# Rebalancing layer-norm statistics between the Vector and Pool engines, restructuring the prologue, and splitting the last routing group

A Trainium2 kernel in raw Bass, reviewed for correctness before it was run.

## The reference

~~~python
import numpy as np
import jax
import jax.numpy as jnp
def _softmax(x, axis=-1):
    return jax.nn.softmax(x, axis=axis)
def _gelu(x):
    return jax.nn.gelu(x, approximate=True)
def _silu(x):
    return jax.nn.silu(x)
def _sigmoid(x):
    return jax.nn.sigmoid(x)
def _layernorm(x, axis=-1, eps=1e-05):
    m = jnp.mean(x, axis=axis, keepdims=True)
    v = jnp.var(x, axis=axis, keepdims=True)
    return (x - m) / jnp.sqrt(v + eps)
def _scatter_add(tgt, idx, src, axis=0):
    return tgt.at[idx].add(src)
def _segment_sum(src, seg, n):
    return jax.ops.segment_sum(src, seg, n)
kernel_name = 'mk_seq_preln_d1_jaxref_r8_c82277'
def setup_inputs(seed: int=0):
    np.random.seed(seed)
    _w = jnp.asarray
    def _L0_attn_setup():
        import jax, jax.numpy as jnp
        import numpy as np
        D_ATT_IN = 128
        NUM_HEADS = 16
        D_Q = 64
        D_V = 64
        D_MODEL = 128
        def _trunc_normal(key, shape, std):
            return jax.random.truncated_normal(key, -3.0, 3.0, shape, dtype=jnp.float32) * std
        key = jax.random.key(seed)
        k_x, k_q, k_k, k_v, k_o = jax.random.split(key, 5)
        def init_w(k, out_f, in_f):
            s = np.sqrt(2.0 / (in_f + out_f))
            return _trunc_normal(k, (out_f, in_f), s)
        return {'in_features': jax.random.normal(k_x, (4, 256, D_ATT_IN), dtype=jnp.float32), 'w_q': init_w(k_q, NUM_HEADS * D_Q, D_ATT_IN), 'w_k': init_w(k_k, NUM_HEADS * D_Q, D_ATT_IN), 'w_v': init_w(k_v, NUM_HEADS * D_V, D_ATT_IN), 'w_o': init_w(k_o, D_MODEL, NUM_HEADS * D_V)}
    _L0_attn_in = _L0_attn_setup()
    def _L0_ffn_setup():
        import jax, jax.numpy as jnp
        import numpy as np
        E, K, D, H = (8, 2, 128, 256)
        B, S = (1, 128)
        def _grouped_swiglu(x_sorted, counts, w1, w2, w3):
            if hasattr(jax.lax, 'ragged_dot'):
                gs = counts.astype(jnp.int32)
                h = jax.nn.silu(jax.lax.ragged_dot(x_sorted, w1, gs)) * jax.lax.ragged_dot(x_sorted, w3, gs)
                return jax.lax.ragged_dot(h, w2, gs)
            pos = jnp.arange(x_sorted.shape[0])
            eid = jnp.searchsorted(jnp.cumsum(counts), pos, side='right')
            out = jnp.zeros((x_sorted.shape[0], w2.shape[-1]), x_sorted.dtype)
            for e in range(w1.shape[0]):
                xm = jnp.where((eid == e)[:, None], x_sorted, 0.0)
                he = jax.nn.silu(xm @ w1[e]) * (xm @ w3[e])
                out = out + he @ w2[e]
            return out
        key = jax.random.key(seed)
        k0, k1, k2, k3, k4 = jax.random.split(key, 5)
        sD = 1.0 / np.sqrt(D)
        sH = 1.0 / np.sqrt(H)
        return {'hidden_states': jax.random.normal(k0, (B, S, D), jnp.float32), 'gate_w': jax.random.normal(k1, (E, D), jnp.float32) * sD, 'w1': jax.random.normal(k2, (E, D, H), jnp.float32) * sD, 'w2': jax.random.normal(k3, (E, H, D), jnp.float32) * sH, 'w3': jax.random.normal(k4, (E, D, H), jnp.float32) * sD}
    _L0_ffn_in = _L0_ffn_setup()
    _d = {'L0_attn_in_features': _L0_attn_in['in_features'], 'L0_attn_w_q': _L0_attn_in['w_q'], 'L0_attn_w_k': _L0_attn_in['w_k'], 'L0_attn_w_v': _L0_attn_in['w_v'], 'L0_attn_w_o': _L0_attn_in['w_o'], 'L0_ffn_gate_w': _L0_ffn_in['gate_w'], 'L0_ffn_w1': _L0_ffn_in['w1'], 'L0_ffn_w2': _L0_ffn_in['w2'], 'L0_ffn_w3': _L0_ffn_in['w3']}
    _x0 = _d['L0_attn_in_features']
    _d['L0_attn_in_features'] = jax.random.normal(jax.random.fold_in(jax.random.key(seed), 1), (4, 1024, 128), dtype=_x0.dtype)
    del _x0
    return _d
def reference(L0_attn_in_features, L0_attn_w_q, L0_attn_w_k, L0_attn_w_v, L0_attn_w_o, L0_ffn_gate_w, L0_ffn_w1, L0_ffn_w2, L0_ffn_w3):
    def _L0_attn_ref(in_features, w_q, w_k, w_v, w_o):
        import jax, jax.numpy as jnp
        import numpy as np
        D_ATT_IN = 128
        NUM_HEADS = 16
        D_Q = 64
        D_V = 64
        D_MODEL = 128
        def _trunc_normal(key, shape, std):
            return jax.random.truncated_normal(key, -3.0, 3.0, shape, dtype=jnp.float32) * std
        q = jnp.einsum('oi,bsi->bso', w_q, in_features)
        k = jnp.einsum('oi,bsi->bso', w_k, in_features)
        v = jnp.einsum('oi,bsi->bso', w_v, in_features)
        s = in_features.shape[-2]
        scores = jnp.einsum('bqd,bkd->bqk', q, k) / jnp.sqrt(jnp.asarray(k.shape[-1], q.dtype))
        causal = jnp.tril(jnp.ones((s, s), dtype=bool))
        scores = jnp.where(causal[None, :, :], scores, -jnp.inf)
        att = jax.nn.softmax(scores, axis=-1)
        ctx = jnp.einsum('bqk,bkd->bqd', att, v)
        return jnp.einsum('oi,bsi->bso', w_o, ctx)
    def _L0_ffn_ref(hidden_states, gate_w, w1, w2, w3):
        import jax, jax.numpy as jnp
        import numpy as np
        E, K, D, H = (8, 2, 128, 256)
        B, S = (1, 128)
        def _grouped_swiglu(x_sorted, counts, w1, w2, w3):
            if hasattr(jax.lax, 'ragged_dot'):
                gs = counts.astype(jnp.int32)
                h = jax.nn.silu(jax.lax.ragged_dot(x_sorted, w1, gs)) * jax.lax.ragged_dot(x_sorted, w3, gs)
                return jax.lax.ragged_dot(h, w2, gs)
            pos = jnp.arange(x_sorted.shape[0])
            eid = jnp.searchsorted(jnp.cumsum(counts), pos, side='right')
            out = jnp.zeros((x_sorted.shape[0], w2.shape[-1]), x_sorted.dtype)
            for e in range(w1.shape[0]):
                xm = jnp.where((eid == e)[:, None], x_sorted, 0.0)
                he = jax.nn.silu(xm @ w1[e]) * (xm @ w3[e])
                out = out + he @ w2[e]
            return out
        x = hidden_states.reshape(-1, D)
        N = x.shape[0]
        scores = jax.nn.softmax(x @ gate_w.T, axis=-1)
        top_scores, sel = jax.lax.top_k(scores, K)
        sel_flat = sel.T.reshape(-1)
        scores_flat = top_scores.T.reshape(-1)
        order = jnp.argsort(sel_flat, stable=True)
        tok_sorted = order % N
        scores_sorted = scores_flat[order]
        counts = jnp.bincount(sel_flat, length=E)
        x_sorted = x[tok_sorted]
        y = _grouped_swiglu(x_sorted, counts, w1, w2, w3)
        weighted = y * scores_sorted[:, None]
        out = jnp.zeros((N, D), x.dtype).at[tok_sorted].add(weighted)
        return out.reshape(hidden_states.shape)
    x = L0_attn_in_features
    x = x + _L0_attn_ref(_layernorm(x, axis=-1), L0_attn_w_q, L0_attn_w_k, L0_attn_w_v, L0_attn_w_o)
    x = x + _L0_ffn_ref(_layernorm(x, axis=-1), L0_ffn_gate_w, L0_ffn_w1, L0_ffn_w2, L0_ffn_w3)
    return x
_drawn_inputs = setup_inputs
def setup_inputs(seed=0):
    import zlib
    import numpy as np
    out = dict(_drawn_inputs(seed))
    spreads = {}
    factors = {}
    for name, (base, spread) in spreads.items():
        noise = np.random.default_rng([zlib.crc32(name.encode()), seed]).standard_normal(out[name].shape)
        drawn = base * np.exp(spread * noise) if base else spread * noise
        out[name] = jnp.asarray(drawn.astype(out[name].dtype))
    for name, factor in factors.items():
        out[name] = (out[name] * factor).astype(out[name].dtype)
    return out
~~~

## The kernel before

This version passed the check below.

Parts that the change does not touch are left out, as marked.

~~~python
from contextlib import ExitStack
import numpy as np
import concourse.bass as bass
from concourse import mybir
P = 128
B, S, D = 4, 1024, 128
E, H, K = 8, 256, 2
F_ATT = 1024
EPS = 1e-5
N_TOK = B * S
QT = S // P
PAIR = 2
NU = PAIR * QT
N_TILES = B * QT
FC = F_ATT // P
GROUPS = [(a, 4) for a in range(0, N_TILES - 8, 4)] + [(N_TILES - 8, 8)]
MOST = max(n for _, n in GROUPS)
NG = len(GROUPS)
HEAD, NEXT = 2, 4
ROWS_RING = 16
GROUPS_OF = {a + n: gr for gr, (a, n) in enumerate(GROUPS) for n in range(GROUPS[gr][1])}
ROW = D + 4
COL_DEST, COL_W = D, D + 1
STRETCH = N_TOK + P
LANES = 8
OUT_LANES = 2 * LANES
MOST_TILES = (K * N_TOK + E * (P - 1)) // P
NT = -(-MOST_TILES // LANES) * LANES
SPARE = NT - K * N_TOK // P
HALF = 4
ROWS_HALF = K * P * sum(n for _, n in GROUPS[:HALF + 1])
NT0 = (ROWS_HALF - E * (P - 1)) // P // LANES * LANES
LISTS = [(0, NT0), (NT0, NT)]
N_PARTS = 5
M0 = NT0 // LANES
XS_ROWS = E * STRETCH + SPARE * P
YB_ROWS = K * N_TOK + (E + SPARE) * P
MASK = -3.0e38
IN_RANGE = "counts add up to K * N_TOK, and the expert number of a list entry is clamped to E - 1"
PARTS = 2
WIDE = H // P * D
UP = PARTS * 2 * H // WIDE
LIST0 = 4
XT_LEAD, TV_LEAD, S_LEAD = 3, 2, 1
STAT1_LEAD, NORM1_LEAD, STAT1_GROUP = 9, 4, 4
PV_LAG, X1_LAG, NORM2_LAG, X2T_LAG, L_LAG, TOP_LAG = 1, 2, 3, 4, 5, 6
ROUTE_LAG, RANK_LAG, PLACE_LAG = 6, 7, 8
def build(nc, x, w_q, w_k, w_v, w_o, gate_w, w1, w2, w3, out):
    f32, bf16 = mybir.dt.float32, mybir.dt.bfloat16
    f32r = mybir.dt.float32r
    i32, u32 = mybir.dt.int32, mybir.dt.uint32
    ALU, ACT, AX = mybir.AluOpType, mybir.ActivationFunctionType, mybir.AxisListType
    ds = bass.ds
    xs = nc.dram_tensor("expert_rows", (XS_ROWS, ROW), f32, kind="Internal").ap()
    yb = nc.dram_tensor("choice_rows", (YB_ROWS, D), f32, kind="Internal").ap()
    ctx = ExitStack()
    with ctx:
        def sb(name, shape, dt=f32):
            return ctx.enter_context(nc.sbuf_tensor(name, shape, dt))
        def pb(name):
            return ctx.enter_context(nc.psum_tensor(name, [P, 512], f32))
        def sem(name):
            return ctx.enter_context(nc.semaphore(name))
        X = sb("X", [P, N_TILES, D])
        W13 = sb("W13", [P, E * PARTS * 2 * H], f32r)
        W13e = W13[:, :].rearrange("p (e s h) -> p e s h", e=E, s=PARTS)
        w2_sb = sb("w2_sb", [P, E * H // P * D])
        A_sb, M_sb = sb("A_sb", [P, P]), sb("M_sb", [P, P])
        gw_sb, gwT = sb("gw_sb", [E, D]), sb("gwT", [P, E])
        identf, identb = sb("identf", [P, P]), sb("identb", [P, P], bf16)
        maskb = sb("maskb", [P, P], bf16)
        before = sb("before", [P, P], bf16)
        onesb = sb("onesb", [P, P], bf16)
        halves = sb("halves", [P, STAT1_GROUP])
        iota8 = sb("iota8", [P, E])
        stretch0 = sb("stretch0", [P, E])
        dests = sb("dests", [P, B // PAIR, PAIR, QT, K])
        xn = sb("xn", [P, 4, D])
        XX = sb("XX", [P, N_TILES + 4, P])
        TL = sb("TL", [P, N_TILES + L_LAG + TV_LEAD, 2 * P + E])
        first = (NU + L_LAG + TV_LEAD) * (2 * P + E)
        TLf = TL[:, :, :].rearrange("p t c -> p (t c)")
        wq_sb, wk_sb, wo_sb, wv_sb = (TLf[:, first + n * F_ATT:first + (n + 1) * F_ATT] for n in range(4))
        wq_sb, wk_sb, wv_sb = (w.rearrange("p (c d) -> p c d", c=FC) for w in (wq_sb, wk_sb, wv_sb))
        Pr = sb("Pr", [P, 2, S])
        PT = sb("PT", [P, 2, S])
        woT = PT[:, 0, 0:FC * P].rearrange("p (c q) -> p c q", c=FC)
        negmax, rowsum, rinv = (sb(n, [P, N_TILES]) for n in ("negmax", "rowsum", "rinv"))
        bn1, bn2 = sb("bn1", [P, N_TILES, 6]), sb("bn2", [P, N_TILES, 6])
        mv1, mv2 = sb("mv1", [P, N_TILES, 2]), sb("mv2", [P, N_TILES, 2])
        ve1, ve2 = sb("ve1", [P, N_TILES]), sb("ve2", [P, N_TILES])
        rstd1, rstd2 = sb("rstd1", [P, N_TILES]), sb("rstd2", [P, N_TILES])
        rows = sb("rows", [P, ROWS_RING, K, ROW])
# ... lines 94 to 119 left out
        FIN = 4
        NF = N_TILES // FIN
        ZF = 4
        yf = XX[:, 0:ZF * K * FIN, :].rearrange("p (z k i) d -> p z k i d", z=ZF, k=K)
        pS = [ctx.enter_context(nc.psum_tensor(f"scores{i}", [P, 1024], f32)) for i in range(2)]
# ... lines 125 to 151 left out
        N_CONST, N_PADS, M_TILES = 6 + K, 10, NT // LANES
        def is_tile(u):
            return 0 <= u < N_TILES
        def blocks(u):
            return u % NU // PAIR + 1
        def keys_of(u):
# ... lines 158 to 179 left out
        LAST_SLOT = N_TILES - 1 + PLACE_LAG
        assert LAST_SLOT + 1 - N_TILES == LANES
        FIRST_STORE = N_TILES + 3
# ... lines 183 to 186 left out
        def _(sp):
            xv = x.rearrange("b (i p) d -> p b i d", p=P)
            Xv = X[:, :, :].rearrange("p (b i) d -> p b i d", b=B)
            for b in range(PAIR):
                sp.dma_start(Xv[:, b, 0:HEAD, :], xv[:, b, 0:HEAD, :]).then_inc(x_head, 16)
            sp.dma_start(wq_sb, w_q.rearrange("(p c) i -> p c i", p=P)).then_inc(wqk_in, 16)
            sp.dma_start(wk_sb, w_k.rearrange("(p c) i -> p c i", p=P)).then_inc(wqk_in, 16)
            for b in range(PAIR):
                sp.dma_start(Xv[:, b, HEAD:NEXT, :], xv[:, b, HEAD:NEXT, :]).then_inc(x_next, 16)
            sp.dma_start(wo_sb, w_o).then_inc(wo_in, 16)
            sp.dma_start(wv_sb, w_v.rearrange("(p c) i -> p c i", p=P)).then_inc(wv_in, 16)
            sp.dma_start(gw_sb[:, :], gate_w).then_inc(gw_in, 16)
            for b in range(PAIR):
                sp.dma_start(Xv[:, b, NEXT:QT, :], xv[:, b, NEXT:QT, :]).then_inc(x_mid, 16)
            for b in range(PAIR, B):
                sp.dma_start(Xv[:, b, :, :], xv[:, b, :, :]).then_inc(x_tail, 16)
            sp.dma_start(w2_sb[:, :].rearrange("p (e d) -> p e d", d=D),
                         w2.rearrange("e (t p) d -> p (e t) d", p=P)).then_inc(w_in, 16)
            for e in range(E):
# ... lines 206 to 208 left out
                sp.dma_start(w13_raw[:, e % 2, H:2 * H], w3[e]).then_inc(raw_in[e % 2], 16)
            sp.wait_ge(pads_rdy, N_PADS)
            sp.dma_start(xs[E * STRETCH:XS_ROWS, :].rearrange("(j p) c -> p j c", p=P),
                         padrows[:, E:, :]).then_inc(padded, 16)
# ... lines 213 to 222 left out
            def rows_of(groups):
                for gr in groups:
                    sp.wait_ge(scattered[gr], 16 * K * GROUPS[gr][1])
            rows_of(range(HALF + 1))
            sp.wait_ge(list_rdy, 1)
# ... lines 228 to 243 left out
            def fetch(c):
                for k in range(K):
                    sp.dma_start(yf[:, c % ZF, k, :, :], yv[:, k, c, :, :]).then_inc(yf_in[c % ZF], 16)
            for c in range(ZF):
                fetch(c)
            for c in range(ZF, NF):
                sp.wait_ge(sum1, c - ZF + 1)
                fetch(c)
            sp.wait_ge(out_done, 16 * NF)
        @block.gpsimd
        def _(pool):
            nc.gpsimd.memset(identf[:, :], 0.0).then_inc(const0, 1)
            pool.wait_ge(const0, 1)
            nc.gpsimd.affine_select(out=identf[:, :], in_=identf[:, :], compare_op=ALU.not_equal, fill=1.0,
                                    base=0, pattern=[[-1, P]], channel_multiplier=1).then_inc(ident_rdy, 1)
            nc.gpsimd.memset(halves[:, :], -0.5).then_inc(consts, 1)
            def rstd_1(u0):
                t = slice(u0, u0 + STAT1_GROUP)
                pool.wait_ge(mv1_rdy, u0 + STAT1_GROUP)
                nc.gpsimd.tensor_scalar_add(ve1[:, t], mv1[:, t, 1], EPS).then_inc(ve1_rdy, 1)
                pool.wait_ge(ve1_rdy, u0 // STAT1_GROUP + 1)
                nc.gpsimd.tensor_tensor(rstd1[:, t], ve1[:, t], halves[:, :], ALU.pow).then_inc(rstd1_rdy, 1)
            def rstd_2(u):
                pool.wait_ge(mv2_rdy, u + 1)
                nc.gpsimd.tensor_scalar_add(ve2[:, u:u + 1], mv2[:, u, 1:2], EPS).then_inc(ve2_rdy, 1)
                pool.wait_ge(ve2_rdy, u + 1)
                nc.gpsimd.tensor_tensor(rstd2[:, u:u + 1], ve2[:, u:u + 1], halves[:, 0:1],
                                        ALU.pow).then_inc(rstd2_rdy, 1)
            def more_constants():
                nc.gpsimd.memset(maskb[:, :], 0.0).then_inc(const0, 1)
                nc.gpsimd.memset(onesb[:, :], 1.0).then_inc(consts, 1)
                pool.wait_ge(const0, 2)
                pool.wait_ge(consts, 2)
                nc.gpsimd.affine_select(out=maskb[:, :], in_=maskb[:, :], compare_op=ALU.is_ge, fill=MASK,
                                        base=0, pattern=[[-1, P]], channel_multiplier=1).then_inc(consts, 1)
                nc.gpsimd.tensor_copy(identb[:, :], identf[:, :]).then_inc(consts, 1)
                nc.gpsimd.affine_select(out=before[:, :], in_=onesb[:, :], compare_op=ALU.is_gt, fill=0.0,
                                        base=0, pattern=[[1, P]], channel_multiplier=-1).then_inc(consts, 1)
                nc.gpsimd.memset(seen[:, 0, :], 0.0).then_inc(consts, 1)
                for k in range(K):
                    nc.gpsimd.iota(dests[:, :, :, :, k].rearrange("p a h (c i) -> p (a h c) i", i=FIN).bitcast(u32),
                                   [[FIN * P, NF], [1, FIN]],
                                   base=k * N_TOK, channel_multiplier=FIN).then_inc(consts, 1)
                nc.gpsimd.iota(iota8[:, :], [[1, E]], base=0, channel_multiplier=0,
                               allow_small_or_imprecise_dtypes=True).then_inc(pads_rdy, 1)
                nc.gpsimd.iota(stretch0[:, :], [[STRETCH, E]], base=0, channel_multiplier=0,
                               allow_small_or_imprecise_dtypes=True).then_inc(pads_rdy, 1)
                nc.gpsimd.iota(iotat[:, :], [[1, NT]], base=0, channel_multiplier=0,
                               allow_small_or_imprecise_dtypes=True).then_inc(pads_rdy, 1)
                nc.gpsimd.memset(zero8[:, :], 0.0).then_inc(pads_rdy, 1)
                nc.gpsimd.memset(cum[:, :, :], 0.0).then_inc(pads_rdy, 1)
                nc.gpsimd.memset(taken[:, :, :], 0.0).then_inc(pads_rdy, 1)
                nc.gpsimd.memset(wcol[:, 0:LIST0].bitcast(f32), 0.0).then_inc(pads_rdy, 1)
                nc.gpsimd.memset(rows[:, :, :, D:ROW], 0.0).then_inc(pads_rdy, 1)
                nc.gpsimd.memset(padrows[:, :, :], 0.0).then_inc(pads_rdy, 1)
                pool.wait_ge(pads_rdy, N_PADS - 1)
                nc.gpsimd.iota(padrows[:, :, COL_DEST].bitcast(u32), [[P, E + SPARE]], base=K * N_TOK,
                               channel_multiplier=1).then_inc(pads_rdy, 1)
            def scatter(gr, u, k):
                if (u, k) == (GROUPS[gr][0], 0):
                    pool.wait_ge(row_rdy, gr + 1)
                nc.gpsimd.indirect_dma_start(
                    xs, bass.IndirectOffsetOnAxis(ap=slots[:, u, k:k + 1], axis=0),
                    rows[:, u % ROWS_RING, k, :], None).then_inc(scattered[gr], 16)
            def store(r, q):
                pool.wait_ge(y_rdy, r * OUT_LANES + q + 1)
                if not isinstance(r, int):
                    pool.sem_inc(held, 1)
                nc.gpsimd.indirect_dma_start(
                    yb, bass.IndirectOffsetOnAxis(ap=ydest[:, q:q + 1], axis=0),
                    ysb[:, q, :], None).then_inc(y_out[q], 16)
            def split(e):
                pool.wait_ge(raw_in[e % 2], 32 * (e // 2 + 1))
                nc.gpsimd.tensor_copy(W13e[:, e, 0, :], w13_raw[:, e % 2, :]).then_inc(split_hi, 1)
                pool.wait_ge(split_hi, e + 1)
                nc.gpsimd.tensor_tensor(W13e[:, e, 1, :], w13_raw[:, e % 2, :], W13e[:, e, 0, :].bitcast(f32),
                                        ALU.subtract).then_inc(split_lo, 1)
            waiting, room = [], 0.0
            for s in range(-STAT1_LEAD, LAST_SLOT + 1):
                u = s + STAT1_LEAD
                if is_tile(u) and u % STAT1_GROUP == STAT1_GROUP - 1:
                    rstd_1(u - STAT1_GROUP + 1)
                if u == STAT1_GROUP - 1:
                    more_constants()
                if is_tile(s - X1_LAG):
                    rstd_2(s - X1_LAG)
                if s % 2 == 0 and 0 <= s < 2 * E:
                    split(s // 2)
                gr = group_at(s, PLACE_LAG)
                if gr is not None:
                    a, n = GROUPS[gr]
                    waiting += [(gr, v, k) for v in range(a, a + n) for k in range(K)]
                room = min(room + (0.55 * blocks(s) + 0.3 if is_tile(s) else 1.0 if s > 0 else 0.0), 3.0)
                while waiting and room >= 1:
                    scatter(*waiting.pop(0))
                    room -= 1
                if s >= FIRST_STORE:
                    store(0, s - FIRST_STORE)
            for t in range(LAST_SLOT + 1 - FIRST_STORE, NT0):
                store(t // OUT_LANES, t % OUT_LANES)
                for _ in range(min(2, len(waiting))):
                    scatter(*waiting.pop(0))
            with pool.Fori(NT0 // OUT_LANES, NT // OUT_LANES) as r:
                for q in range(OUT_LANES):
                    store(r, q)
            for q in range(NT % OUT_LANES):
                store(NT // OUT_LANES, q)
        @block.tensor
        def _(pe):
            mm = nc.tensor.matmul
            def mixed_read(s):
                if has_tl(s - 1):
                    pe.wait_ge(tl_ev, n_tl(s - 1))
                else:
                    wait(pe, xx_ev, n_xx(s - 1))
                gr = group_at(s - 1, RANK_LAG)
                if gr is not None:
                    pe.wait_ge(place_rdy, gr + 1)
            def transposes(s):
                if xx_apart(s):
                    wait(pe, xx_ev, n_xx(s - 2))
                else:
                    mixed_read(s)
                to = xx_bank(s)
                u, v = s + XT_LEAD, s - X2T_LAG
                if is_tile(u):
                    pe.wait_ge(xn_rdy, u + 1)
                    i = nc.tensor.transpose(to[:, 0:P], xn[:, u % 4, :], identf[:, :])
                if is_tile(v):
                    pe.wait_ge(x2_rdy, v + 1)
                    i = nc.tensor.transpose(to[:, P:2 * P], rows[:, v % ROWS_RING, 0, 0:D], identf[:, :])
                i.then_inc(xx_mm, 1)
            def scores(u):
                pe.wait_ge(tl_ev, n_tl(u - TV_LEAD))
                k0, w = keys_of(u)[0], blocks(u) * P
                for c in range(0, w, 512):
                    n = min(512, w - c) // P
                    first = k0 + PAIR * (c // P)
                    keys = XX[:, first:first + PAIR * (n - 1) + 1:PAIR, :]
                    mm(pS[u % 2][:, c:c + n * P], TL[:, u, 0:P], keys, start=True, stop=c + 512 < w)
                mm(pS[u % 2][:, w - P:w], identb[:, :], maskb[:, :], start=False, stop=True).then_inc(s_mm, 1)
            def projections(s):
                if xx_apart(s):
                    pe.wait_ge(xx_ev, n_xx(s - 1))
                    mixed_read(s)
                else:
                    pe.wait_ge(xx_ev, n_xx(s))
                    if not has_xx(s):
                        mixed_read(s)
                u, v = s + TV_LEAD, s - L_LAG
                if is_tile(u):
                    mm(pM[:, 0:P], A_sb[:, :], XX[:, u, :], start=True, stop=True)
                    i = mm(pM[:, P:2 * P], XX[:, u, :], M_sb[:, :], start=True, stop=True)
                if is_tile(v):
                    i = mm(pM[:, 2 * P:2 * P + E], XX[:, N_TILES + v % 4, :], gwT[:, :], start=True, stop=True)
# ... lines 399 to 408 left out
            def ranks(gr):
# ... lines 410 to 413 left out
                R_ = pM[:, 0:n * E].rearrange("p (a e) -> p a e", a=n)
# ... lines 415 to 437 left out
            for c in range(FC):
                nc.tensor.transpose(pT[c // 4][:, c % 4 * P:(c % 4 + 1) * P], wo_c[:, c, :],
                                    identf[:, :]).then_inc(woT_mm, 1)
            pe.wait_ge(gw_in, 16)
            nc.tensor.transpose(pO[:, 0:E], gw_sb[:, :], identf[0:E, 0:E]).then_inc(gwT_mm, 1)
            pe.wait_ge(wv_in, 16)
            pe.wait_ge(woT_rdy, 2)
            for c in range(FC):
                i = mm(pS[1][:, 0:P], wv_sb[:, c, :], woT[:, c, :], start=c == 0, stop=c == FC - 1)
            i.then_inc(M_mm, 1)
            transposes(1 - XT_LEAD)
            pe.wait_ge(A_rdy, 1)
            pe.wait_ge(M_rdy, 1)
            pe.wait_ge(gwT_rdy, 1)
            pe.wait_ge(consts, N_CONST)
            def turn_x(m, j):
# ... lines 454 to 545 left out
        def _(act):
# ... lines 547 to 558 left out
            def out_pt(u):
                for c in range(chunks(u + 1) - chunks(u)):
                    n = chunks(u) + c
                    w = (min(4 * c + 4, blocks(u)) - 4 * c) * P
                    act.wait_ge(pt_mm, n + 1)
                    copy(PT[:, u % 2, 4 * c * P:4 * c * P + w], pT[n % 2][:, 0:w], ACT.Copy).then_inc(pt_ev, 1)
            def exps(u):
                w = blocks(u) * P
                act.wait_ge(max_rdy, u + 1)
                copy(Pr[:, u % 2, 0:w], pS[u % 2][:, 0:w], ACT.Exp, bias=negmax[:, u:u + 1], scale=1.0,
                     accum_out=rowsum[:, u:u + 1]).then_inc(p_rdy, 1)
            def silu(m, j):
# ... lines 571 to 575 left out
            def exp_logits(gr):
                a, n = GROUPS[gr]
                act.wait_ge(dlog_rdy, gr + 1)
                copy(elog[:, a:a + n, :], dlog[:, a:a + n, :], ACT.Exp).then_inc(elog_rdy, 1)
            for s in range(-XT_LEAD, LAST_SLOT + 1):
                if s >= N_TILES:
                    silu(0, s - N_TILES)
# ... lines 583 to 586 left out
                if s == -XT_LEAD:
                    act.wait_ge(A_mm, 1)
                    copy(A_sb[:, :], pS[0][:, 0:P], ACT.Copy, scale=float(F_ATT) ** -0.5).then_inc(A_rdy, 1)
                    act.wait_ge(woT_mm, FC)
                    copy(woT[:, FC // 2:, :].rearrange("p c q -> p (c q)"), pT[1][:, :], ACT.Copy).then_inc(woT_rdy, 1)
                if has_tl(s):
                    out_tl(s)
                if is_tile(s):
                    out_pt(s)
                if is_tile(s + S_LEAD):
                    exps(s + S_LEAD)
                if group_at(s, ROUTE_LAG) is not None:
                    exp_logits(group_at(s, ROUTE_LAG))
            with act.Fori(1, M_TILES) as m:
                for j in range(LANES):
                    silu(m, j)
                    out_g(m + (j - 1) // LANES, (j - 1) % LANES)
            out_g(M_TILES - 1, LANES - 1)
            ov = out.rearrange("b (c i p) d -> (b c) p i d", c=NF // B, i=FIN)
            for c in range(NF):
                act.wait_ge(sum1, c + 1)
                act.dma_start(ov[c], X[:, c * FIN:(c + 1) * FIN, :]).then_inc(out_done, 16)
        @block.vector
        def _(dve):
            v = nc.vector
            def stats1(u):
                v.bn_stats(bn1[:, u, :], X[:, token_tile(u), :]).then_inc(bn1_rdy, 1)
            def aggregate1(u):
                dve.wait_ge(bn1_rdy, u + 1)
                v.bn_aggr(mv1[:, u, :], bn1[:, u, :]).then_inc(mv1_rdy, 1)
            def norm1(u):
                dve.wait_ge(rstd1_rdy, u // STAT1_GROUP + 1)
                wait(dve, xx_mm, n_xx(u - 4 - XT_LEAD) if u >= 4 else 0)
                v.tensor_scalar(xn[:, u % 4, :], X[:, token_tile(u), :], mv1[:, u, 0:1], rstd1[:, u:u + 1],
                                ALU.subtract, ALU.mult).then_inc(xn_rdy, 1)
            def maximum(u):
                dve.wait_ge(s_mm, u + 1)
                v.tensor_reduce(negmax[:, u:u + 1], pS[u % 2][:, 0:blocks(u) * P], AX.X, ALU.max,
                                negate=True).then_inc(max_rdy, 1)
            def inverse(u):
                dve.wait_ge(p_rdy, u + 1)
                v.reciprocal(rinv[:, u:u + 1], rowsum[:, u:u + 1]).then_inc(rinv_rdy, 1)
            def attend(u):
                dve.wait_ge(rinv_rdy, u + 1)
                dve.wait_ge(pv_mm, u + 1)
                v.scalar_tensor_tensor(out=X[:, token_tile(u), :], in0=pO[:, 0:D], scalar=rinv[:, u:u + 1],
                                       in1=X[:, token_tile(u), :], op0=ALU.mult, op1=ALU.add).then_inc(x1_rdy, 1)
            def stats2(u):
                dve.wait_ge(x1_rdy, u + 1)
                v.bn_stats(bn2[:, u, :], X[:, token_tile(u), :]).then_inc(bn2_rdy, 1)
            def aggregate2(u):
                dve.wait_ge(bn2_rdy, u + 1)
                v.bn_aggr(mv2[:, u, :], bn2[:, u, :]).then_inc(mv2_rdy, 1)
            def norm2(u):
                dve.wait_ge(rstd2_rdy, u + 1)
                gr = GROUPS_OF.get(u - ROWS_RING)
                if gr is not None and u - ROWS_RING == GROUPS[gr][0]:
                    dve.wait_ge(scattered[gr], 16 * K * GROUPS[gr][1])
                v.tensor_scalar(rows[:, u % ROWS_RING, :, 0:D],
                                X[:, token_tile(u):token_tile(u) + 1, :].to_broadcast([P, K, D]),
                                mv2[:, u, 0:1], rstd2[:, u:u + 1], ALU.subtract, ALU.mult).then_inc(x2_rdy, 1)
            def top_values(u):
                dve.wait_ge(tl_ev, n_tl(u + L_LAG))
                v.max(top[:, u, :], TL[:, u + L_LAG + TV_LEAD, 2 * P:]).then_inc(top_rdy, 1)
            def top_experts(u):
                dve.wait_ge(top_rdy, u + 1)
                v.max_index(topi[:, u, :], top[:, u, :], TL[:, u + L_LAG + TV_LEAD, 2 * P:]).then_inc(topi_rdy, 1)
            def route(gr):
                a, n = GROUPS[gr]
                t = slice(a, a + n)
                dve.wait_ge(topi_rdy, a + n)
                v.tensor_tensor(hot[:, t, :, :], topi[:, t, 0:K].unsqueeze(3).to_broadcast([P, n, K, E]),
# ... lines 659 to 662 left out
                dve.wait_ge(hot_rdy, gr + 1)
                v.tensor_tensor(chosen[:, t, :], hot[:, t, 0, :], hot[:, t, 1, :], ALU.add).then_inc(chosen_rdy, 1)
                dve.wait_ge(chosen_rdy, gr + 1)
                with nc.allow_low_precision("counts of at most 4"):
                    v.tensor_reduce(newc[:, gr, :], chosen[:, t, :].rearrange("p a e -> p e a"), AX.X,
                                    ALU.add).then_inc(newc_rdy, 1)
                dve.wait_ge(newc_rdy, gr + 1)
                v.tensor_tensor(seen[:, gr + 1, :], seen[:, gr, :], newc[:, gr, :], ALU.add).then_inc(seen_rdy, 1)
            def places(gr):
                a, n = GROUPS[gr]
                dve.wait_ge(rank_mm, gr + 1)
                if gr in (HALF, NG - 1):
                    link(v.tensor_copy(cnt[:, gr // (NG - 1), :], pM[0:1, n * E:(n + 1) * E]))
                v.tensor_tensor(place[:, a:a + n, :], pM[:, 0:n * E].rearrange("p (a e) -> p a e", a=n),
                                stretch0[:, :].unsqueeze(1).to_broadcast([P, n, E]), ALU.add).then_inc(place_rdy, 1)
            def place_rows(gr):
                a, n = GROUPS[gr]
                t = slice(a, a + n)
                r = slice(a % ROWS_RING, a % ROWS_RING + n)
                dve.wait_ge(place_rdy, gr + 1)
                v.tensor_tensor(picked[:, gr % 2, 0:n, :, :], hot[:, t, :, :],
                                place[:, t, :].unsqueeze(2).to_broadcast([P, n, K, E]),
                                ALU.mult).then_inc(picked_rdy, 1)
                dve.wait_ge(elog_rdy, gr + 1)
                v.tensor_reduce(esum[:, t], elog[:, t, :], AX.X, ALU.add).then_inc(esum_rdy, 1)
                for h in range(PAIR):
                    i0 = a % NU // PAIR
                    v.tensor_copy(rows[:, r.start + h:r.stop:PAIR, :, COL_DEST].bitcast(u32),
                                  dests[:, a // NU, h, i0:i0 + n // PAIR, :].bitcast(u32))
                dve.wait_ge(esum_rdy, gr + 1)
                v.reciprocal(einv[:, t], esum[:, t]).then_inc(einv_rdy, 1)
                dve.wait_ge(picked_rdy, gr + 1)
                with nc.allow_low_precision("row numbers, exact in float32"):
                    v.tensor_reduce(slots[:, t, :], picked[:, gr % 2, 0:n, :, :], AX.X, ALU.add)
                dve.wait_ge(einv_rdy, gr + 1)
                v.tensor_tensor(rows[:, r, :, COL_W], elog[:, t, 0:K], einv[:, t].unsqueeze(2).to_broadcast([P, n, K]),
# ... lines 699 to 704 left out
            def list_tiles(l, part):
                t0, t1 = LISTS[l]
                n, t = t1 - t0, slice(t0, t1)
                if part == 0:
                    if l == 1:
                        v.tensor_tensor(pad0[:, :], cnt[:, l, :], stretch0[0:1, :], ALU.add).then_inc(pad0_rdy, 1)
                    link(v.tensor_scalar(cnti[:, l, :], cnt[:, l, :], float(l * (P - 1)), None, ALU.add))
                    link(v.tensor_scalar(ntiles[:, l, :], cnti[:, l, :], P.bit_length() - 1, None, ALU.logical_shift_right))
                    link(v.tensor_copy(ntf[:, l, :], ntiles[:, l, :]))
                elif part == 1:
                    link(v.tensor_tensor(new[:, l, :], ntf[:, l, :], taken[:, l, 0:E], ALU.subtract))
                    link(v.tensor_tensor_scan(cum[:, l, 1:], new[:, l, :], zero8[:, :], 0.0, ALU.add, ALU.add))
                    if l == 0:
                        link(v.tensor_scalar(cum[:, l, 1:], cum[:, l, 1:], float(n), None, ALU.min))
                        link(v.tensor_tensor(taken[:, 1, 0:E], cum[:, l, 1:], cum[:, l, 0:E], ALU.subtract))
                elif part == 2:
                    held_by_list = taken[:, 1, 0:E] if l == 0 else new[:, l, :]
                    v.tensor_tensor(past[:, t, :], cum[:, l, 1:].unsqueeze(1).to_broadcast([1, n, E]),
                                    iotat[:, 0:n].unsqueeze(2).to_broadcast([1, n, E]), ALU.is_le)
# ... lines 724 to 727 left out
                elif part == 3:
                    v.tensor_reduce(e_of[:, t], past[:, t, :], AX.X, ALU.add)
                    link(v.tensor_reduce(s_of[:, t], pasts[:, t, :], AX.X, ALU.add))
                else:
                    v.tensor_scalar(wcol[:, LIST0 + t0:LIST0 + t1], e_of[:, t], float(E - 1), float(WIDE),
                                    ALU.min, ALU.mult)
                    link(v.scalar_tensor_tensor(out=i_of[:, t], in0=s_of[:, t], scalar=taken[:, l, 0:1],
                                                in1=iotat[:, 0:n], op0=ALU.add, op1=ALU.add))
                    link(v.tensor_scalar(r_of[:, t], i_of[:, t], float(P), None, ALU.mult))
                    v.scalar_tensor_tensor(out=row0[:, t], in0=e_of[:, t], scalar=float(STRETCH), in1=r_of[:, t],
                                           op0=ALU.mult, op1=ALU.add).then_inc(list_rdy, 1)
            def out_x(m, j):
                dve.wait_ge(xT_mm, m * LANES + j + 1)
# ... lines 741 to 749 left out
            def weighted(r, q):
                m, j = r * (OUT_LANES // LANES) + q // LANES, q % LANES
                if not isinstance(r, int) or r >= 1:
                    dve.wait_ge(y_out[q], 16 * r)
                v.tensor_copy(ydest[:, q:q + 1], xt[:, j, COL_DEST:COL_DEST + 1].bitcast(u32))
                dve.wait_ge(y_mm, m * LANES + j + 1)
                v.tensor_scalar(ysb[:, q, :], product_bank(m, j)[:, 0:D], xt[:, j, COL_W:COL_W + 1], None,
                                ALU.mult).then_inc(y_rdy, 1)
            def tile_step(r, q):
                def of(q):
                    return r * (OUT_LANES // LANES) + q // LANES, q % LANES
                more = not isinstance(r, int) or r * OUT_LANES + q + 2 < NT
                if more:
                    out_x(*of(q + 2))
                gated(*of(q))
                if q >= 2:
                    weighted(r, q - 2)
                if more:
                    rest_x(*of(q + 2))
            for s in range(-STAT1_LEAD, LAST_SLOT + 1):
                u1, u2 = s + STAT1_LEAD, s - X1_LAG
                if group_at(s, PLACE_LAG) is not None:
                    places(group_at(s, PLACE_LAG))
                if is_tile(u2):
                    inverse(u2)
                if is_tile(u1):
                    if u1 == 0:
                        dve.wait_ge(x_head, 32)
                    if u1 == HEAD * PAIR:
                        dve.wait_ge(x_next, 32)
                    if u1 == NEXT * PAIR:
                        dve.wait_ge(x_mid, 32)
                    if u1 == NU:
                        dve.wait_ge(x_tail, 32)
                    stats1(u1)
                if is_tile(u2):
                    attend(u2)
                if is_tile(u1):
                    aggregate1(u1)
                if is_tile(u2):
                    stats2(u2)
                if is_tile(s + NORM1_LEAD):
                    norm1(s + NORM1_LEAD)
                if is_tile(s + S_LEAD):
                    maximum(s + S_LEAD)
                if is_tile(u2):
                    aggregate2(u2)
                if is_tile(s - TOP_LAG):
                    top_values(s - TOP_LAG)
                if is_tile(s - NORM2_LAG):
                    norm2(s - NORM2_LAG)
                if is_tile(s - TOP_LAG):
                    top_experts(s - TOP_LAG)
                if s == -NORM1_LEAD:
                    dve.wait_ge(woT_mm, FC // 2)
                    v.tensor_copy(woT[:, 0:FC // 2, :].rearrange("p c q -> p (c q)"), pT[0][:, :]).then_inc(woT_rdy, 1)
                if s == 1 - NORM1_LEAD:
                    dve.wait_ge(gwT_mm, 1)
                    v.tensor_copy(gwT[:, :], pO[:, 0:E]).then_inc(gwT_rdy, 1)
                    dve.wait_ge(M_mm, 1)
                    v.tensor_copy(M_sb[:, :], pS[1][:, 0:P]).then_inc(M_rdy, 1)
                    dve.wait_ge(pads_rdy, N_PADS)
                if group_at(s, ROUTE_LAG) is not None:
                    route(group_at(s, ROUTE_LAG))
                if group_at(s, PLACE_LAG) is not None:
                    place_rows(group_at(s, PLACE_LAG))
                part = s - (GROUPS[HALF][0] + GROUPS[HALF][1] - 1 + PLACE_LAG)
                if 0 <= part < N_PARTS:
                    list_tiles(0, part)
                if s == N_TILES:
                    for j in range(2):
                        out_x(0, j)
                        rest_x(0, j)
                if s >= N_TILES:
                    tile_step(0, s - N_TILES)
            for t in range(LANES, OUT_LANES + 2):
                tile_step(0, t)
                if t % 2 == 0 and (t - LANES) // 2 < N_PARTS:
                    list_tiles(1, (t - LANES) // 2)
            with dve.Fori(1, (NT - 2) // OUT_LANES) as r:
# ... lines 830 to 836 left out
            for c in range(NF):
                Xc = X[:, c * FIN:(c + 1) * FIN, :]
                dve.wait_ge(yf_in[c % ZF], 16 * K * (c // ZF + 1))
                v.tensor_tensor(Xc, Xc, yf[:, c % ZF, 0, :, :], ALU.add).then_inc(sum0, 1)
                dve.wait_ge(sum0, c + 1)
                v.tensor_tensor(Xc, Xc, yf[:, c % ZF, 1, :, :], ALU.add).then_inc(sum1, 1)
_INS = ["L0_attn_in_features", "L0_attn_w_q", "L0_attn_w_k", "L0_attn_w_v", "L0_attn_w_o",
        "L0_ffn_gate_w", "L0_ffn_w1", "L0_ffn_w2", "L0_ffn_w3"]
_OUT = (B, S, D)
def kernel(**inputs):
# ... lines 847 to 850 left out
    for name in _INS:
        a = np.ascontiguousarray(inputs[name])
        arrays[name] = a
        args.append(nc.dram_tensor(name, a.shape, mybir.dt.from_np(a.dtype), kind="ExternalInput").ap())
    out = nc.dram_tensor("out", _OUT, mybir.dt.float32, kind="ExternalOutput").ap()
# ... lines 856 to 859 left out
~~~

## The change

The change takes the epsilon additions off Pool and puts them on the Vector engine as `variance1` and `variance2`, so Pool keeps only the power. Statistics for the first sixteen tiles become a straight prologue in groups of four, and the main Vector loop now starts at `-S_LEAD`. The last routing group of eight tiles is split into two and six, so fewer rows remain to be scattered when attention ends. Pool also converts the expert weights one per slot and issues scatters at a higher rate.

~~~diff
--- before.py
+++ after.py
@@ -12,9 +12,9 @@
 PAIR = 2
 NU = PAIR * QT
 N_TILES = B * QT
 FC = F_ATT // P
-GROUPS = [(a, 4) for a in range(0, N_TILES - 8, 4)] + [(N_TILES - 8, 8)]
+GROUPS = [(a, 4) for a in range(0, N_TILES - 8, 4)] + [(N_TILES - 8, 2), (N_TILES - 6, 6)]
 MOST = max(n for _, n in GROUPS)
 NG = len(GROUPS)
 HEAD, NEXT = 2, 4
 ROWS_RING = 16
@@ -41,9 +41,10 @@
 WIDE = H // P * D
 UP = PARTS * 2 * H // WIDE
 LIST0 = 4
 XT_LEAD, TV_LEAD, S_LEAD = 3, 2, 1
-STAT1_LEAD, NORM1_LEAD, STAT1_GROUP = 9, 4, 4
+STAT1_GROUP, STAT1_EARLY = 4, 16
+NORM1_LEAD = 4
 PV_LAG, X1_LAG, NORM2_LAG, X2T_LAG, L_LAG, TOP_LAG = 1, 2, 3, 4, 5, 6
 ROUTE_LAG, RANK_LAG, PLACE_LAG = 6, 7, 8
 def build(nc, x, w_q, w_k, w_v, w_o, gate_w, w1, w2, w3, out):
     f32, bf16 = mybir.dt.float32, mybir.dt.bfloat16
@@ -258,15 +259,11 @@
                                     base=0, pattern=[[-1, P]], channel_multiplier=1).then_inc(ident_rdy, 1)
             nc.gpsimd.memset(halves[:, :], -0.5).then_inc(consts, 1)
             def rstd_1(u0):
                 t = slice(u0, u0 + STAT1_GROUP)
-                pool.wait_ge(mv1_rdy, u0 + STAT1_GROUP)
-                nc.gpsimd.tensor_scalar_add(ve1[:, t], mv1[:, t, 1], EPS).then_inc(ve1_rdy, 1)
                 pool.wait_ge(ve1_rdy, u0 // STAT1_GROUP + 1)
                 nc.gpsimd.tensor_tensor(rstd1[:, t], ve1[:, t], halves[:, :], ALU.pow).then_inc(rstd1_rdy, 1)
             def rstd_2(u):
-                pool.wait_ge(mv2_rdy, u + 1)
-                nc.gpsimd.tensor_scalar_add(ve2[:, u:u + 1], mv2[:, u, 1:2], EPS).then_inc(ve2_rdy, 1)
                 pool.wait_ge(ve2_rdy, u + 1)
                 nc.gpsimd.tensor_tensor(rstd2[:, u:u + 1], ve2[:, u:u + 1], halves[:, 0:1],
                                         ALU.pow).then_inc(rstd2_rdy, 1)
             def more_constants():
@@ -283,8 +280,9 @@
                 for k in range(K):
                     nc.gpsimd.iota(dests[:, :, :, :, k].rearrange("p a h (c i) -> p (a h c) i", i=FIN).bitcast(u32),
                                    [[FIN * P, NF], [1, FIN]],
                                    base=k * N_TOK, channel_multiplier=FIN).then_inc(consts, 1)
+            def routing_constants():
                 nc.gpsimd.iota(iota8[:, :], [[1, E]], base=0, channel_multiplier=0,
                                allow_small_or_imprecise_dtypes=True).then_inc(pads_rdy, 1)
                 nc.gpsimd.iota(stretch0[:, :], [[STRETCH, E]], base=0, channel_multiplier=0,
                                allow_small_or_imprecise_dtypes=True).then_inc(pads_rdy, 1)
@@ -318,23 +316,26 @@
                 pool.wait_ge(split_hi, e + 1)
                 nc.gpsimd.tensor_tensor(W13e[:, e, 1, :], w13_raw[:, e % 2, :], W13e[:, e, 0, :].bitcast(f32),
                                         ALU.subtract).then_inc(split_lo, 1)
             waiting, room = [], 0.0
-            for s in range(-STAT1_LEAD, LAST_SLOT + 1):
-                u = s + STAT1_LEAD
+            rstd_1(0)
+            more_constants()
+            for u0 in range(STAT1_GROUP, STAT1_EARLY, STAT1_GROUP):
+                rstd_1(u0)
+            routing_constants()
+            for s in range(LAST_SLOT + 1):
+                u = s + STAT1_EARLY
                 if is_tile(u) and u % STAT1_GROUP == STAT1_GROUP - 1:
                     rstd_1(u - STAT1_GROUP + 1)
-                if u == STAT1_GROUP - 1:
-                    more_constants()
                 if is_tile(s - X1_LAG):
                     rstd_2(s - X1_LAG)
-                if s % 2 == 0 and 0 <= s < 2 * E:
-                    split(s // 2)
+                if s < E:
+                    split(s)
                 gr = group_at(s, PLACE_LAG)
                 if gr is not None:
                     a, n = GROUPS[gr]
                     waiting += [(gr, v, k) for v in range(a, a + n) for k in range(K)]
-                room = min(room + (0.55 * blocks(s) + 0.3 if is_tile(s) else 1.0 if s > 0 else 0.0), 3.0)
+                room = min(room + (0.6 * blocks(s) + 0.5 if is_tile(s) else 2.0), 4.0)
                 while waiting and room >= 1:
                     scatter(*waiting.pop(0))
                     room -= 1
                 if s >= FIRST_STORE:
@@ -613,8 +614,12 @@
                 v.bn_stats(bn1[:, u, :], X[:, token_tile(u), :]).then_inc(bn1_rdy, 1)
             def aggregate1(u):
                 dve.wait_ge(bn1_rdy, u + 1)
                 v.bn_aggr(mv1[:, u, :], bn1[:, u, :]).then_inc(mv1_rdy, 1)
+            def variance1(u0):
+                t = slice(u0, u0 + STAT1_GROUP)
+                dve.wait_ge(mv1_rdy, u0 + STAT1_GROUP)
+                v.tensor_scalar(ve1[:, t], mv1[:, t, 1], EPS, None, ALU.add).then_inc(ve1_rdy, 1)
             def norm1(u):
                 dve.wait_ge(rstd1_rdy, u // STAT1_GROUP + 1)
                 wait(dve, xx_mm, n_xx(u - 4 - XT_LEAD) if u >= 4 else 0)
                 v.tensor_scalar(xn[:, u % 4, :], X[:, token_tile(u), :], mv1[:, u, 0:1], rstd1[:, u:u + 1],
@@ -636,8 +641,11 @@
                 v.bn_stats(bn2[:, u, :], X[:, token_tile(u), :]).then_inc(bn2_rdy, 1)
             def aggregate2(u):
                 dve.wait_ge(bn2_rdy, u + 1)
                 v.bn_aggr(mv2[:, u, :], bn2[:, u, :]).then_inc(mv2_rdy, 1)
+            def variance2(u):
+                dve.wait_ge(mv2_rdy, u + 1)
+                v.tensor_scalar(ve2[:, u:u + 1], mv2[:, u, 1:2], EPS, None, ALU.add).then_inc(ve2_rdy, 1)
             def norm2(u):
                 dve.wait_ge(rstd2_rdy, u + 1)
                 gr = GROUPS_OF.get(u - ROWS_RING)
                 if gr is not None and u - ROWS_RING == GROUPS[gr][0]:
@@ -765,51 +773,64 @@
                 if q >= 2:
                     weighted(r, q - 2)
                 if more:
                     rest_x(*of(q + 2))
-            for s in range(-STAT1_LEAD, LAST_SLOT + 1):
-                u1, u2 = s + STAT1_LEAD, s - X1_LAG
+            def statistics(u0):
+                for u in range(u0, u0 + STAT1_GROUP):
+                    stats1(u)
+                for u in range(u0, u0 + STAT1_GROUP):
+                    aggregate1(u)
+                variance1(u0)
+            dve.wait_ge(x_head, 32)
+            statistics(0)
+            dve.wait_ge(x_next, 32)
+            statistics(STAT1_GROUP)
+            for u in range(2):
+                norm1(u)
+            dve.wait_ge(woT_mm, FC // 2)
+            v.tensor_copy(woT[:, 0:FC // 2, :].rearrange("p c q -> p (c q)"), pT[0][:, :]).then_inc(woT_rdy, 1)
+            dve.wait_ge(gwT_mm, 1)
+            v.tensor_copy(gwT[:, :], pO[:, 0:E]).then_inc(gwT_rdy, 1)
+            for u in range(2, NORM1_LEAD):
+                norm1(u)
+            dve.wait_ge(x_mid, 32)
+            statistics(2 * STAT1_GROUP)
+            statistics(3 * STAT1_GROUP)
+            dve.wait_ge(M_mm, 1)
+            v.tensor_copy(M_sb[:, :], pS[1][:, 0:P]).then_inc(M_rdy, 1)
+            dve.wait_ge(x_tail, 32)
+            for s in range(-S_LEAD, LAST_SLOT + 1):
+                u1, u2 = s + STAT1_EARLY, s - X1_LAG
+                if s == 0:
+                    dve.wait_ge(pads_rdy, N_PADS)
                 if group_at(s, PLACE_LAG) is not None:
                     places(group_at(s, PLACE_LAG))
                 if is_tile(u2):
                     inverse(u2)
-                if is_tile(u1):
-                    if u1 == 0:
-                        dve.wait_ge(x_head, 32)
-                    if u1 == HEAD * PAIR:
-                        dve.wait_ge(x_next, 32)
-                    if u1 == NEXT * PAIR:
-                        dve.wait_ge(x_mid, 32)
-                    if u1 == NU:
-                        dve.wait_ge(x_tail, 32)
+                if u1 >= STAT1_EARLY and is_tile(u1):
                     stats1(u1)
                 if is_tile(u2):
                     attend(u2)
-                if is_tile(u1):
+                if u1 >= STAT1_EARLY and is_tile(u1):
                     aggregate1(u1)
                 if is_tile(u2):
                     stats2(u2)
-                if is_tile(s + NORM1_LEAD):
+                if s >= 0 and is_tile(s + NORM1_LEAD):
                     norm1(s + NORM1_LEAD)
+                if is_tile(u2):
+                    aggregate2(u2)
                 if is_tile(s + S_LEAD):
                     maximum(s + S_LEAD)
+                if u1 >= STAT1_EARLY and is_tile(u1) and u1 % STAT1_GROUP == STAT1_GROUP - 1:
+                    variance1(u1 - STAT1_GROUP + 1)
                 if is_tile(u2):
-                    aggregate2(u2)
+                    variance2(u2)
                 if is_tile(s - TOP_LAG):
                     top_values(s - TOP_LAG)
                 if is_tile(s - NORM2_LAG):
                     norm2(s - NORM2_LAG)
                 if is_tile(s - TOP_LAG):
                     top_experts(s - TOP_LAG)
-                if s == -NORM1_LEAD:
-                    dve.wait_ge(woT_mm, FC // 2)
-                    v.tensor_copy(woT[:, 0:FC // 2, :].rearrange("p c q -> p (c q)"), pT[0][:, :]).then_inc(woT_rdy, 1)
-                if s == 1 - NORM1_LEAD:
-                    dve.wait_ge(gwT_mm, 1)
-                    v.tensor_copy(gwT[:, :], pO[:, 0:E]).then_inc(gwT_rdy, 1)
-                    dve.wait_ge(M_mm, 1)
-                    v.tensor_copy(M_sb[:, :], pS[1][:, 0:P]).then_inc(M_rdy, 1)
-                    dve.wait_ge(pads_rdy, N_PADS)
                 if group_at(s, ROUTE_LAG) is not None:
                     route(group_at(s, ROUTE_LAG))
                 if group_at(s, PLACE_LAG) is not None:
                     place_rows(group_at(s, PLACE_LAG))
~~~

## The check

The check is the build for the chip, then a run in the instruction-level simulator with its race detector on. The run must end, and the outputs must be finite and agree with the reference within bounds. The ways it can end:

A. it passes
B. a data race: two accesses to the same memory (SBUF, PSUM or DRAM) that nothing orders, a PSUM bank conflict among them
C. a semaphore race: a wait that different increments can meet, or an increment or clear that is not ordered with a wait and can change what the wait sees
D. deadlock or hang: instructions wait on each other for ever, whether the build finds the cycle, the simulator stops, or the run times out
E. NaN or inf turns up in an output or on the way
F. wrong values: finite, but they differ from the reference by more than the check allows
G. a read of memory that was never written or still holds another tile's data, or an access out of bounds
H. the build refuses the kernel: no space, an operand or instruction that the hardware rules do not allow, or a check of the builder such as low-precision accumulation
I. the chip stops the program with an error

## The review, before the run

**Layer-norm chain 1.** `stats1` raises `bn1_rdy`, `aggregate1` waits for `u + 1`, and `variance1` waits for `mv1_rdy` at `u0 + STAT1_GROUP`. Pool's `rstd_1` waits for `ve1_rdy` at `u0 // STAT1_GROUP + 1`, and `norm1` waits for `rstd1_rdy`. The prologue gives four `ve1_rdy` increments (tiles 0, 4, 8, 12). The loop gives four more at s = 3, 7, 11, 15. Pool issues `rstd_1` before the loop for 0, 4, 8, 12 and in the loop at the same four slots. That is eight against eight, with one producer per semaphore. `norm1` still has `mv1` ordered through this chain.

**Layer-norm chain 2.** `variance2(s-2)` and `rstd_2(s-2)` share slot s. `norm2(s-3)` needs the Pool result of slot s-1. Safe.

**Input arrival.** Tiles 0–3 need rows `0:HEAD` (`x_head`), 4–7 need `x_next`, 8–15 need `x_mid`, and 16 onward need `x_tail`. Every wait is 32 for two DMAs, and SP reaches all of these loads without waiting on a compute engine.

**Prologue cycles.** `norm1(0)` and `norm1(1)` come before the `woT` and `gwT` copies. PE's `transposes(1 - XT_LEAD)` needs only `xn_rdy` 2. The `M_sb` copy now follows statistics 8–15, which wait only on DMA. Pool's constants need `ve1_rdy` 1, and `routing_constants` needs `ve1_rdy` 4; both precede any Vector wait on `pads_rdy`. `consts` still totals 8 and `pads_rdy` 10. The wait at s = 0 precedes the first use of `iota8` (slot 9) and `stretch0` (slot 11). `maximum(0)` at s = -1 needs three or four normalised tiles at most, and four are ready.

**Weight split.** `split(s)` for s < 8 waits on `raw_in`, with unchanged counts. W13 is its own tensor.

**Groups.** Sizes are 6·4 + 2 + 6 = 32, and NG becomes 8. The count index `gr // (NG - 1)` is 0 for group 4 and 1 for group 7. Ring slices are 8:10 and 10:16, inside sixteen. `dests` slices are 4:5 and 5:8, which match the stepped `rows` slices of one and three. `picked` alternates on `gr % 2` and is now sized for six, the new maximum. Reuse of ring rows 8–15 is guarded by `norm2(24)` and `norm2(28)` waiting on `scattered[2]` and `scattered[3]`.

**Scatter pacing.** Group 0 is issued in Pool slots 11–12, group 1 by 19, group 2 by 22 and group 3 by 25. The reuse waits at slots 19, 23, 27 and 31 are therefore met. Group 4 is out at slot 28, before the expert phase. After slot 39 eight scatters remain, and they drain two per store.

**Least trusted place: slots 32–33.** Group 6 is now ranked at slot 32 and placed at slot 33, while logits and expert steps run together. `ranks(6)` must follow the slot-32 evacuation of `pM`. `mixed_read(33)` then waits for `place_rdy` 7, and `places(6)` opens Vector slot 33. Vector must first finish `tile_step(0, 0)`, which needs the transpose of tile 2 and the silu of tile 0.

ACT runs `silu(0, 0)` before `out_tl(32)`, so the old version already forced PE to issue tile 0's up product before slot 33. The `if not has_xx(s): mixed_read(s)` branch matters only at s = 36, which suggests late slots share `pM`. That would put the up product before `projections(32)`, and so before `ranks(6)`. The transpose of tile 2 belongs naturally to step 0, since Vector's step 0 reads it first. The PE loop body is not shown, so a small deadlock risk remains. The same holds for a hidden leftover use of the removed `STAT1_LEAD`.

**PSUM.** Rank results occupy `pM` columns 0–15 for n = 2 and 0–55 for n = 6. The existing `place_rdy` wait covers the rewrite.

**Numerics.** Epsilon is the same float32 addition on another engine. Counts up to six are exact in bf16.

Chances: A 0.81, B 0.04, C 0.02, D 0.07, E 0.01, F 0.02, G 0.01, H 0.02, I 0.00.

Forecast: A

## The result

The version failed with a data race.

~~~text
RaceCondition: Single-core race (core 0)
READ(halves) without proper synchronization with prior op WRITE(halves) which is Pool instruction #8, but this READ is only synchronized with Pool instructions through #5.
Prior Instruction I-509 :  PL Memset out=[dt.float32@halves_set:[[4, 128], [1, 4]]] mode=Const constant=3204448256  update:S[consts]++1
Current Instruction I-511 :  PL TensorTensor wait:S[ve1_rdy]>=1 out=[dt.float32@rstd1_set:[[32, 128], [1, 4]]] in=[dt.float32@ve1_set:[[32, 128], [1, 4]], dt.float32@halves_set:[[4, 128], [1, 4]]] op=AluOpType.pow  update:S[rstd1_rdy]++1
~~~

## The repair

A later version passed the same check. Against the failing version:

~~~diff
--- before.py
+++ after.py
@@ -311,18 +311,19 @@
                     yb, bass.IndirectOffsetOnAxis(ap=ydest[:, q:q + 1], axis=0),
                     ysb[:, q, :], None).then_inc(y_out[q], 16)
             def split(e):
                 pool.wait_ge(raw_in[e % 2], 32 * (e // 2 + 1))
                 nc.gpsimd.tensor_copy(W13e[:, e, 0, :], w13_raw[:, e % 2, :]).then_inc(split_hi, 1)
                 pool.wait_ge(split_hi, e + 1)
                 nc.gpsimd.tensor_tensor(W13e[:, e, 1, :], w13_raw[:, e % 2, :], W13e[:, e, 0, :].bitcast(f32),
                                         ALU.subtract).then_inc(split_lo, 1)
             waiting, room = [], 0.0
+            pool.wait_ge(consts, 1)
             rstd_1(0)
             more_constants()
             for u0 in range(STAT1_GROUP, STAT1_EARLY, STAT1_GROUP):
                 rstd_1(u0)
             routing_constants()
             for s in range(LAST_SLOT + 1):
                 u = s + STAT1_EARLY
                 if is_tile(u) and u % STAT1_GROUP == STAT1_GROUP - 1:
                     rstd_1(u - STAT1_GROUP + 1)
~~~

## Why

The race is on `halves`, the tile of −0.5 exponents that Pool's power reads. It is not on the layer-norm statistics.

**Writer.** Pool fills the tile with `nc.gpsimd.memset(halves[:, :], -0.5).then_inc(consts, 1)`. The message calls this I-509, Pool instruction #8.

**Reader.** The first reader is the power in `rstd_1(0)`. It takes `ve1[:, t]` and `halves[:, :]` and raises `rstd1_rdy`. The message calls it I-511, and its only wait is `ve1_rdy` >= 1.

**Why the earlier version passed.** There, Pool itself ran `nc.gpsimd.tensor_scalar_add(ve1[:, t], mv1[:, t, 1], EPS).then_inc(ve1_rdy, 1)` just before the power. That add stood after the memset in Pool's program. The wait for `ve1_rdy` was therefore met by a later Pool instruction. The message counts knowledge in the form "Pool instructions through #5", so here the wait met by Pool's add also covers the Pool instructions before it. The wait named only `ve1`, but it ordered `halves` as well.

**What the change did.** The add moved to Vector as `variance1`, and the increment of `ve1_rdy` moved with it. Before `variance1(0)`, Vector waits on `x_head`, `bn1_rdy` and `mv1_rdy`. These are raised by DMA and by Vector, so none carries knowledge of the `halves` memset to Pool.

Pool's one earlier wait is `pool.wait_ge(const0, 1)`, which is met by the memset of `identf`, before the `halves` memset. That fits the #5 in the message, though the numbering of Pool instructions is not printed.

**Why only this read is exposed.** `more_constants()` contains `pool.wait_ge(consts, 2)`. Before that wait, only the `halves` and `onesb` memsets raise `consts`, so 2 means both are done. Every later `rstd_1` and every `rstd_2` comes after it. `rstd_1(0)` is called before `more_constants()` and has nothing of the kind.

**The repair.** The whole difference is one line before `rstd_1(0)`: `pool.wait_ge(consts, 1)`. At that point in Pool's program only the `halves` memset has been issued with an increment of `consts`; the `onesb` memset comes later in the same stream. The value 1 can therefore mean only that `halves` is written. The wait names the producer of the data being read, so it is a real ordering and not a way around the check.

It adds no cycle, because the memset precedes the wait in Pool's order and waits only on the `identf` memset. The count of `consts` does not change, so PE's wait for `N_CONST` = 8 is unaffected.

The groups of two and six tiles, the straight prologue, the one-per-slot weight split, the scatter pacing and `variance2` stayed as they were, and the version with the added wait passed. None of them caused this failure.

**Not settled.** The failing run stopped at this first report and shows nothing about the instructions after it. Whether the power would have read wrong values in that run is not shown.

## On a chip

The Trainium skill's GPSIMD Engine Reference says that Pool instructions in a row are not a barrier between the Q7 cores and that a core can read stale bytes in partitions that another core wrote in the instruction before; here the memset and the power run over the same partitions, so each core would read what it wrote itself, a case the page does not settle. By the code, the power also waits for a chain that begins with the load of `X`, so the memset has probably landed long before. Harm on a chip is not ruled out, but it is unlikely and was not run; a stale exponent would spoil `rstd1` for tiles 0 to 3.

## The review in hindsight

The miss is in "Layer-norm chain 1": "Pool's `rstd_1` waits for `ve1_rdy` at `u0 // STAT1_GROUP + 1`", closed with "That is eight against eight, with one producer per semaphore." The counts are right, but of the power's inputs the step followed only `ve1`. The power has a second input, `halves`, which the review never mentions. Nowhere did it ask whether constants written earlier on Pool are ordered for Pool's own reads.

The diff showed the loss. The removed line `nc.gpsimd.tensor_scalar_add(ve1[:, t], mv1[:, t, 1], EPS).then_inc(ve1_rdy, 1)` made the wait a wait of Pool on Pool; the new producer is `variance1` on Vector. Searching for waits on `consts` in Pool's program finds `pool.wait_ge(consts, 2)` inside `more_constants()`, called after `rstd_1(0)`.

The review did handle the order of `more_constants()` and `rstd_1(0)` under "Prologue cycles", but asked of that order only whether anything could deadlock. Its distrust went to slots 32–33, where the passing later version shows no fault. B was given 0.04.

## What to carry to other kernels

When an instruction moves to another engine, its semaphore increment moves too, and a wait on that semaphore can lose what it implied about the old engine's earlier work. For each such wait, list all the operands of the instructions behind it, constants included, and find for each one a wait that cannot be met before its writer is done. Program order on Pool did not count as that wait for this race detector, so look hardest at the first use of a constant, before any later wait happens to cover it.
